# A change to a kernel

A Trainium2 kernel in raw Bass. Each change is traced through the code before it is run; then its result is given, and at the end why.

## The inputs

From the reference program:

~~~python
kernel_name = 'mk_conv_preact_d2_conv_nchw64_r2_a839ab'
~~~

The reference program's inputs, by name, type and shape:

~~~text
x: float32 [32, 32, 56, 56]
L0_conv_weight: float32 [32, 3136, 288]
L0_conv_bias: float32 [32, 3136]
L1_conv_W_emb: float32 [32, 32]
L1_conv_b_emb: float32 [32]
L1_conv_W_att: float32 [64, 1]
L1_conv_b_att: float32 [1]
L1_conv_W_conv: float32 [64, 32]
L1_conv_b_conv: float32 [32]
L1_conv_gamma: float32 [32]
L1_conv_beta: float32 [32]
~~~

## The kernel

This version passes the check below. Parts that the changes do not touch are left out, as marked.

~~~python
from contextlib import ExitStack
import concourse.bass as bass
# ... lines 3 to 8 stand in the diff
BATCH, C, H, W = 32, 32, 56, 56
N = H * W
K = 3
IN_DIM = C * K * K
NEIGHBOURS = 16
P = 128
PER = P // C
GROUPS = BATCH // PER
# ... lines 17 to 22 left out
QN = N // PER
QH = H // PER
ROWLEN = C + 1
TCOLS = 112
TSTEP = N // TCOLS
def gate(engine, sem, value, passed):
    engine.wait_ge(sem, value)
    engine.sem_inc(passed, 1)
def normalise_input(nc, x, xg):
    x_rows = x.rearrange("b c h w -> (b c) (h w)")
    with ExitStack() as stack:
        enter = stack.enter_context
# ... lines 35 to 38 left out
        std = enter(nc.sbuf_tensor("std", [P, 2], FP32))
        scale = enter(nc.sbuf_tensor("scale", [P, 2], FP32))
        shift = enter(nc.sbuf_tensor("shift", [P, 2], FP32))
        eps = enter(nc.sbuf_tensor("eps", [P, 1], FP32))
# ... lines 43 to 45 left out
        cleared = enter(nc.semaphore("n0_cleared"))
        chain = enter(nc.semaphore("n0_chain"))
# ... lines 48 to 52 left out
        stored0 = enter(nc.semaphore("n0_stored0"))
        stored1 = enter(nc.semaphore("n0_stored1"))
        block = enter(nc.Block())
        x_loaded = [x_loaded0, x_loaded1]
        stored = [stored0, stored1]
        x_free_credit = 2
        @block.gpsimd
        def _(pool):
            with pool.Fori(0, GROUPS // 2) as i:
                for par in range(2):
                    g = i * 2 + par
                    pool.wait_ge(normed, g + 1)
                    pool.dma_start(x_in[:, par, :], x_rows[bass.ds(g * P, P), :]).then_inc(x_loaded[par], 16)
# ... lines 66 to 114 left out
def convolve(nc, weight, xg, conv):
    SLOTS = 4
    AHEAD = 2
    CHUNKS = W // (2 * SLOTS)
    KC = K * C
    with ExitStack() as stack:
        enter = stack.enter_context
        windows = enter(nc.sbuf_tensor("windows", [KC, 2, PER, BATCH * WP], FP32))
        w_in = enter(nc.sbuf_tensor("w_in", [P, 2, SLOTS, IN_DIM], FP32))
        w_turned = enter(nc.sbuf_tensor("w_turned", [KC, 4, K * P], FP32))
        conv_sb = enter(nc.sbuf_tensor("conv_sb", [P, BATCH, QN], FP32))
        ident = enter(nc.sbuf_tensor("ident_c", [P, P], FP32))
        w_ps = enter(nc.psum_tensor("w_ps", [P, SLOTS, 512], FP32))
# ... lines 128 to 133 left out
        turned = enter(nc.semaphore("c_turned"))
# ... lines 135 to 138 left out
        passed = enter(nc.semaphore("c_passed"))
        block = enter(nc.Block())
# ... lines 141 to 173 left out
        def _(pool):
            nc.gpsimd.memset(ident[:], 0.0).then_inc(ident_ready, 1)
            pool.wait_ge(ident_ready, 1)
            nc.gpsimd.affine_select(out=ident[:], in_=ident[:], compare_op=ALU.not_equal, fill=1.0, base=0,
                                    pattern=[[-1, P]], channel_multiplier=1).then_inc(ident_ready, 1)
# ... lines 179 to 183 left out
            def turn(before, s, u):
                pe.wait_ge(wt_ready, before + (s + 1))
                for k in range(K):
                    last = nc.tensor.transpose(w_ps[0:KC, s, k * P:(k + 1) * P], w_in[:, u, s, k::K], ident[:])
                last.then_inc(turned, 1)
# ... lines 189 to 207 left out
        def _(act):
            act.sem_inc(wt_ready, WT_FREE)
            def body(row, before, j, r, u):
                if u is None:
                    return
                for s in range(SLOTS):
                    act.wait_ge(turned, before + (s + 1 + TURN_FREE))
                    act.wait_ge(multiplied, before + (s - SLOTS + 1 + MUL_FREE))
                    nc.scalar.activation(w_turned[:, s, :], w_ps[0:KC, s, 0:K * P], ACT.Copy).then_inc(wt_ready, 1)
            each_half(act, body)
# ... lines 218 to 231 left out
def prepare(nc, x, conv, bias, W_emb, W_att, feat, unit, base, half_sq, share, table):
# ... lines 233 to 239 left out
    with ExitStack() as stack:
        enter = stack.enter_context
# ... lines 242 to 252 left out
        halves = enter(nc.sbuf_tensor("halves", [P, 2 * PER], FP32))
        shares = enter(nc.sbuf_tensor("shares", [P, 2 * PER], FP32))
# ... lines 255 to 260 left out
        cleared = enter(nc.semaphore("p_cleared"))
        shares_made = enter(nc.semaphore("p_shares"))
        const_ready = enter(nc.semaphore("p_ready"))
        chain = enter(nc.semaphore("p_chain"))
# ... lines 265 to 282 left out
        block = enter(nc.Block())
        loaded, stored = [loaded0, loaded1], [stored0, stored1]
        mean, var, std, scale, shift, sumsq, norm, rnorm = range(8)
# ... lines 286 to 372 left out
        def _(act):
            act.wait_ge(const_ready, 1)
            with act.Fori(0, GROUPS // 2) as i:
                for par in range(2):
# ... lines 377 to 391 left out
                    nc.scalar.activation(squares[:, :], feat_sb[:, par, :], ACT.Square,
                                         scale=col(par, rnorm)).then_inc(squares_ready, 1)
# ... lines 394 to 403 left out
        def _(pe):
# ... lines 405 to 408 left out
            with pe.Fori(0, GROUPS // 2) as i:
                for par in range(2):
                    g = i * 2 + par
                    pe.wait_ge(feat_ready, g + 1)
                    for t in range(TBANKS):
# ... lines 414 to 417 left out
                        for k in range(t * TBANK, min((t + 1) * TBANK, TSTEP)):
                            at = (k - t * TBANK) * TW
                            last = nc.tensor.matmul(table_ps[0:TCOLS, t % TRING, at:at + TW],
# ... lines 421 to 431 left out
        def _(pool):
            pool.sem_inc(half_ready, 1)
            pool.sem_inc(table_ready, 1)
            pool.wait_ge(cleared, 1)
            nc.gpsimd.affine_select(out=to_table[:, :, 0:C], in_=to_table[:, :, 0:C], compare_op=ALU.not_equal, fill=1.0,
                                    base=0, pattern=[[-C, PER], [-1, C]], channel_multiplier=1).then_inc(cleared, 1)
            with pool.Fori(0, GROUPS // 2) as i:
                for par in range(2):
                    g = i * 2 + par
# ... lines 441 to 446 stand in the diff
LAST = N % P
# ... lines 448 to 455 stand in the diff
        here = at % PAIR
        self.par, self.ring, self.half, self.c = here % 2, here % RING, here // TILES, here % TILES
        self.group = self.c // Y_TILES
        self.group_par = (self.half * Y_GROUPS + self.group) % 2
    def count(self, rate=1, extra=0):
        return self.i * (PAIR * rate) + (self.at * rate + extra)
    def same_par(self, rate, extra=0):
        return self.i * (TILES * rate) + (self.at // 2 * rate + extra)
    def batch(self, rate=1, extra=0):
        return self.i * (2 * rate) + (self.at // TILES * rate + extra)
    def pair(self, rate, extra=0):
        return self.i * rate + (self.at // PAIR * rate + extra)
    def groups(self, extra=0):
        return self.i * (2 * Y_GROUPS) + (self.at // TILES * Y_GROUPS + self.group + extra)
# ... lines 470 to 476 stand in the diff
    def begins_group(self):
        return self.c % Y_TILES == 0
    def ends_group(self):
        return self.c % Y_TILES == Y_TILES - 1 or self.c == TILES - 1
def each_step(engine, body):
    def fixed(s):
        body(lambda lag: Tile(0, s - lag) if 0 <= s - lag < ALL else None)
    for s in range(-1, STORE_LAG):
        fixed(s)
    with engine.Fori(0, BATCH // 2 - 1) as i:
        for k in range(PAIR):
# ... lines 488 to 508 stand in the diff
    NEVER = -3.0e38
    MARGIN = 1.0e12
# ... lines 511 to 528 stand in the diff
        found = enter(nc.sbuf_tensor("found", [P, 2, PARTS, H8], FP32))
        rest = enter(nc.sbuf_tensor("rest", [P, PARTS * H8], FP32))
        weight8 = enter(nc.sbuf_tensor("weight8", [P, PARTS, H8], FP32))
        best = enter(nc.sbuf_tensor("best", [P, NEIGHBOURS], FP32))
        bound = enter(nc.sbuf_tensor("bound", [P, 2], FP32))
        bound_low = enter(nc.sbuf_tensor("bound_low", [P, 2], FP32))
        over = enter(nc.sbuf_tensor("over", [P, 2], FP32))
        under = enter(nc.sbuf_tensor("under", [P, 2], FP32))
        margin = enter(nc.sbuf_tensor("margin", [P, 2], FP32))
# ... lines 538 to 544 stand in the diff
        ident = enter(nc.sbuf_tensor("ident_a", [P, P], FP32))
        emb_bias = enter(nc.sbuf_tensor("emb_bias", [C + 1, 1], FP32))
        spread = enter(nc.sbuf_tensor("spread", [C + 1, P], FP32))
        att_own = enter(nc.sbuf_tensor("att_own", [C + 1, 1], FP32))
        att_other = enter(nc.sbuf_tensor("att_other", [C + 1, 1], FP32))
        att_bias = enter(nc.sbuf_tensor("att_bias", [P, 1], FP32))
        y_own = enter(nc.sbuf_tensor("y_own", [KD, C], FP32))
        y_agg = enter(nc.sbuf_tensor("y_agg", [P, C], FP32))
        ps = enter(nc.psum_tensor("psum", [P, 8 * BANK], FP32))
        cleared = enter(nc.semaphore("a_cleared"))
        const_loaded = enter(nc.semaphore("a_const"))
        spread_ready = enter(nc.semaphore("a_spread"))
        bias_made = enter(nc.semaphore("a_bias"))
        bias_ready = enter(nc.semaphore("a_bias_ready"))
# ... lines 559 to 566 stand in the diff
        rises_ready = enter(nc.semaphore("a_rises"))
        logits_ready = enter(nc.semaphore("a_logits"))
        doubt_ready = enter(nc.semaphore("a_doubt"))
# ... lines 570 to 577 stand in the diff
        turned_act = enter(nc.semaphore("a_turned_act"))
        turned_dve = enter(nc.semaphore("a_turned_dve"))
        summed = enter(nc.semaphore("a_summed"))
        agg_ready = enter(nc.semaphore("a_agg"))
        feat0 = enter(nc.semaphore("a_feat0"))
        feat1 = enter(nc.semaphore("a_feat1"))
        y_made = enter(nc.semaphore("a_y_made"))
# ... lines 585 to 604 stand in the diff
                sp.dma_start(att_own[C:C + 1, :], b_att.rearrange("(k o) -> k o", o=1)).then_inc(const_loaded, 16)
                sp.dma_start(att_other[0:C, :], W_att[C:2 * C, :]).then_inc(const_loaded, 16)
                sp.dma_start(y_own[0:C, :], W_conv[0:C, :]).then_inc(const_loaded, 16)
# ... lines 608 to 654 stand in the diff
            pe.sem_inc(scored, SCORED_FREE)
            pe.sem_inc(summed, SUMMED_FREE)
            pe.sem_inc(y_made, FEAT_FREE)
            pe.wait_ge(const_loaded, 16 * (6 + PER))
            pe.wait_ge(spread_ready, 1)
            nc.tensor.matmul(ps[:, 0:1], spread[:], att_own[:], start=True, stop=False)
            nc.tensor.matmul(ps[:, 0:1], spread[:], att_other[:], start=False, stop=True).then_inc(bias_made, 1)
# ... lines 662 to 679 stand in the diff
                    gate(pe, doubts_in, t.count(), pe_passed)
                nc.tensor.matmul(ps[0:1, FLAG:FLAG + 1], above[:], ones[:], start=True, stop=True).then_inc(doubts_made, 1)
            def turn(t, g):
                begun = not (isinstance(t.i, int) and t.at == 0)
# ... lines 684 to 693 stand in the diff
                    j = g * GROUP + u
                    width = min(P, N - j * P)
                    last = nc.tensor.transpose(ps[0:width, bank + u * P:bank + (u + 1) * P],
                                               masked[:, t.ring, j * P:j * P + width], ident[:])
                last.then_inc(turned, 1)
# ... lines 699 to 708 stand in the diff
                                            turned_sb[0:width, t.par, j, :], start=j < PER, stop=j + PER >= TILES)
                    if j + PER >= TILES:
                        last.then_inc(summed, 1)
            def convolve_1x1(t):
                gate(pe, agg_ready, t.count(1, 1), pe_passed)
                gate(pe, feat_in[t.group_par], t.same_group_par(16, 16), pe_passed)
                gate(pe, y_in, t.groups(Y_FREE), pe_passed)
                width = t.group_at()[1]
                first = Y_TILES * P - width if t.c < TILES - 1 else P - width
                out = ps[Y0:Y0 + C, Y_BANK:Y_BANK + width]
# ... lines 719 to 759 stand in the diff
                act.wait_ge(bias_ready, 1)
                act.wait_ge(batch_in[t.half], t.pair(16 * LOADS, 16 * LOADS))
                nc.scalar.activation(own[:, t.half, 0:TILES - 1], rows[:, t.half, 0:TILES - 1, C], ACT.Identity,
                                     bias=att_bias[:, 0:1]).then_inc(own_ready, 1)
# ... lines 764 to 792 stand in the diff
                                     accum_out=total[:, t.par:t.par + 1]).then_inc(exp_ready, 1)
# ... lines 794 to 800 stand in the diff
            def body(tile):
# ... lines 802 to 837 stand in the diff
                nc.vector.memset(over[:, k:k + 1], 1.0 + (k + 1) * TINY).then_inc(chain, 1)
# ... lines 839 to 848 stand in the diff
                instruction.then_inc(chain, 1)
                steps[0] += 1
                return steps[0]
# ... lines 852 to 860 left out
            def settle_doubts(t):
                dve.wait_ge(doubts_made, t.count(1, 1))
# ... lines 863 to 867 left out
                with dve.If(in_doubt > 0):
                    nc.vector.match_replace(s, best[:, 0:H8], s, NEVER).then_inc(chain, 1)
                    dve.wait_ge(chain, n + 1)
                    nc.vector.max(best[:, H8:NEIGHBOURS], s).then_inc(chain, 1)
                    dve.wait_ge(chain, n + 2)
                    nc.vector.match_replace(s, best[:, H8:NEIGHBOURS], s, NEVER).then_inc(chain, 1)
                    dve.wait_ge(chain, n + 3)
                    nc.vector.tensor_scalar(s, s, -1.0, None, ALU.mult).then_inc(chain, 1)
                    nc.vector.memset(bound[:], 1.0e38).then_inc(chain, 1)
                with dve.Else():
# ... lines 878 to 905 stand in the diff
                dve.wait_ge(y_stored[t.group_par], t.same_group_par(16, 16))
                width = t.group_at()[1]
                nc.vector.tensor_copy(y_sb[Y0:Y0 + C, t.group_par, 0:width], ps[Y0:Y0 + C, Y_BANK:Y_BANK + width]).then_inc(y_in, 1)
            def body(tile):
# ... lines 910 to 953 stand in the diff
                clear_chain()
            each_step(dve, body)
def normalise_output(nc, y, base, gamma, beta, out):
# ... lines 957 to 959 left out
    with ExitStack() as stack:
        enter = stack.enter_context
# ... lines 962 to 969 left out
        cleared = enter(nc.semaphore("o_cleared"))
        const_loaded = enter(nc.semaphore("o_const"))
        average_ready = enter(nc.semaphore("o_average"))
        chain = enter(nc.semaphore("o_chain"))
# ... lines 974 to 980 left out
        stored = [enter(nc.semaphore(f"o_s{g}")) for g in range(GROUPS)]
        block = enter(nc.Block())
        mean, second, dev, std, scale, shift, eps, var = range(8)
# ... lines 984 to 986 left out
        def _(sp):
            for b in range(PER):
                for i, src in enumerate((gamma, beta)):
                    sp.dma_start(affine[C * b:C * (b + 1), i:i + 1], src.rearrange("(c o) -> c o", o=1)).then_inc(const_loaded, 16)
            for g in range(GROUPS):
                sp.dma_start(y_all[:, g, :], y_rows[g * P:(g + 1) * P, :]).then_inc(y_loaded[g], 16)
            for g in range(GROUPS):
                if g >= 4:
                    sp.wait_ge(stored[g - 4], 16)
                sp.dma_start(base_sb[:, g % 4, :], base_rows[g * P:(g + 1) * P, :]).then_inc(base_loaded[g], 16)
        @block.gpsimd
        def _(pool):
            nc.gpsimd.memset(average[:], 0.0).then_inc(average_ready, 1)
            for n, d in enumerate(range(1 - PER, PER)):
                pool.wait_ge(average_ready, n + 1)
                nc.gpsimd.affine_select(out=average[:], in_=average[:], compare_op=ALU.not_equal, fill=1.0 / PER,
                                        base=C * d, pattern=[[-1, P]], channel_multiplier=1).then_inc(average_ready, 1)
            for g in range(GROUPS):
                pool.wait_ge(added, g + 1)
                pool.dma_start(out_rows[g * P:(g + 1) * P, :], y_all[:, g, :]).then_inc(stored[g], 16)
            for g in range(GROUPS):
                pool.wait_ge(stored[g], 16)
# ... lines 1009 to 1045 left out
        def _(pe):
            pe.wait_ge(average_ready, 2 * PER)
            pe.wait_ge(cleared, 1)
            nc.tensor.matmul(average_ps[:, 0:1], average[:], moments[:, 0:1], start=True, stop=True).then_inc(averaged, 1)
            pe.wait_ge(cleared, 2)
            nc.tensor.matmul(average_ps[:, 1:2], average[:], col(second), start=True, stop=True).then_inc(averaged, 1)
        @block.scalar
        def _(act):
            act.wait_ge(cleared, 3)
            nc.scalar.activation(col(std), col(var), ACT.Sqrt, bias=col(eps)).then_inc(std_ready, 1)
            act.wait_ge(coef_ready, 1)
            for g in range(GROUPS):
                nc.scalar.activation(y_all[:, g, :], y_all[:, g, :], ACT.Relu, bias=col(shift), scale=col(scale)).then_inc(relu_ready, 1)
def build(nc, x, weight, bias, W_emb, b_emb, W_att, b_att, W_conv, b_conv, gamma, beta, out):
    xg = nc.dram_tensor("xg", [C, HP, BATCH, WP], FP32).ap()
# ... lines 1061 to 1071 stand in the diff
_OUTS = [((BATCH, C, H, W), "float32")]
def kernel(**inputs):
    import numpy as _np
# ... lines 1075 to 1089 left out
~~~

## The check

Each version is built for the chip and then run in the instruction-level simulator with its race detector on. The run must end, and the outputs must be finite and agree with the reference within bounds. A version can fail by a data race, a semaphore race, a deadlock, NaN or inf, wrong values, a read of memory that it has not written, or a refusal by the build. The simulator fills memory that was never written with NaN and refuses most reads of bytes that still belong to an earlier tile. The race detector takes semaphore waits and drains, with what follows from them, as order. Queue order serves between TensorE's matmuls and transposes, except in the row-tile case below; on another engine it does not order a compute instruction's write after an earlier compute instruction's read, whatever the distance. It also counts as data races, when nothing orders them, two engines on one PSUM bank and 32-partition quadrant, reads included; two matmuls from different row tiles of one tiling mode into one bank and quadrant; and two Pool instructions in which different Q7 cores both read or both write the same 16 partitions, the cores being counted from each operand's start partition. A wait on an engine's compute instruction covers its earlier compute instructions. Most reads of SBUF or PSUM bytes last written under another tensor's name are refused, padding included.

## Change 1, to the kernel above

~~~diff
--- before.py
+++ after.py
@@ -3,6 +3,7 @@
 from concourse import mybir
 FP32 = mybir.dt.float32
 U32 = mybir.dt.uint32
+BF16 = mybir.dt.bfloat16
 ALU = mybir.AluOpType
 ACT = mybir.ActivationFunctionType
 AX = mybir.AxisListType
@@ -441,6 +442,36 @@
                     pool.wait_ge(stored[par], (i + 1) * (16 * STORES))
                     pool.dma_start(x1_sb[:, par, :], conv_rows[bass.ds(g * P, P), :]).then_inc(loaded[par], 16)
                     pool.dma_start(x_sb[:, par, :], x_rows[bass.ds(g * P, P), :]).then_inc(loaded[par], 16)
+def split_halves(nc, half_sq, pieces):
+    COLS = BATCH * N // P
+    with ExitStack() as stack:
+        enter = stack.enter_context
+        whole = enter(nc.sbuf_tensor("whole", [P, COLS], FP32))
+        left = enter(nc.sbuf_tensor("left", [P, 2, COLS], FP32))
+        piece = enter(nc.sbuf_tensor("piece", [P, 3, COLS], BF16))
+        loaded = enter(nc.semaphore("s_loaded"))
+        chain = enter(nc.semaphore("s_chain"))
+        cut = enter(nc.semaphore("s_cut"))
+        stored = enter(nc.semaphore("s_stored"))
+        block = enter(nc.Block())
+        @block.sync
+        def _(sp):
+            sp.dma_start(whole[:, :], half_sq.rearrange("(p n) -> p n", p=P)).then_inc(loaded, 16)
+            for k in range(3):
+                sp.wait_ge(cut, k + 1)
+                sp.dma_start(pieces[k, :].rearrange("(p n) -> p n", p=P), piece[:, k, :]).then_inc(stored, 16)
+            sp.wait_ge(stored, 48)
+        @block.vector
+        def _(dve):
+            dve.wait_ge(loaded, 16)
+            here = whole[:, :]
+            for k in range(3):
+                nc.vector.tensor_copy(piece[:, k, :], here).then_inc(cut, 1)
+                if k < 2:
+                    dve.wait_ge(cut, k + 1)
+                    nc.vector.tensor_tensor(left[:, k, :], here, piece[:, k, :], ALU.subtract).then_inc(chain, 1)
+                    dve.wait_ge(chain, k + 1)
+                    here = left[:, k, :]
 TILES = -(-N // P)
 PAIR = 2 * TILES
 ALL = BATCH * TILES
@@ -448,8 +479,9 @@
 RING = 5
 Y_TILES = 4
 Y_GROUPS = -(-TILES // Y_TILES)
-Y_LAG = 5
-STORE_LAG = 7
+SUM_LAG = 4
+Y_LAG = 6
+STORE_LAG = 8
 class Tile:
     def __init__(self, i, at):
         self.i, self.at = i, at
@@ -470,7 +502,8 @@
     def same_group_par(self, rate, extra=0):
         return self.i * (Y_GROUPS * rate) + ((self.at // TILES * Y_GROUPS + self.group) // 2 * rate + extra)
     def queries(self):
-        return bass.ds(self.batch(N, min(self.c * P, N - P)), P)
+        first = min(self.c * P, N - P)
+        return slice(first, first + P)
     def group_at(self):
         first = self.group * Y_TILES * P
         return first, min(Y_TILES * P, N - first)
@@ -488,21 +521,21 @@
             body(lambda lag: Tile(i, STORE_LAG + k - lag))
     for s in range(STORE_LAG + ALL - PAIR, ALL + STORE_LAG):
         fixed(s)
-def attend(nc, feat, unit, half_sq, share, table, W_emb, b_emb, W_att, b_att, W_conv, b_conv, y):
+def attend(nc, feat, unit, pieces, share, table, W_emb, b_emb, W_att, b_att, W_conv, b_conv, y):
     BANK = 512
-    RT = 2
     SCH = 392
-    QUAD = 4 * SCH
-    F1 = 64
+    QUAD = PER * SCH
     KD = C + 1
+    PIECES = 3
+    KP = C * (PER - 1) + PIECES
     H8 = NEIGHBOURS // 2
     PART = 224
     PARTS = N // PART
     EARLY = PARTS // 2
+    POOL_COLS = N // 2
     GROUP = 4
     T_GROUPS = -(-TILES // GROUP)
-    ACT_GROUPS = 4
-    DVE_GROUPS = T_GROUPS - ACT_GROUPS
+    ACT_GROUPS = T_GROUPS - 1
     T_BANK, SUM_BANK, Y_BANK = 4 * BANK, 6 * BANK, 7 * BANK
     FLAG = Y_BANK + BANK - 1
     Y0 = 32
@@ -511,18 +544,19 @@
     TINY = 2.0 ** -22
     OWN = TILES
     STEEP = 1.0 - SLOPE
-    LOADS = 8
+    LOADS = 2 * PER + 4
+    SCORED, SUMMED = 2 * PER, PER
     with ExitStack() as stack:
         enter = stack.enter_context
-        queries = enter(nc.sbuf_tensor("queries", [F1 + KD, 2, P], FP32))
-        points = enter(nc.sbuf_tensor("points", [F1 + KD, 2, N], FP32))
+        points = enter(nc.sbuf_tensor("points", [P, 2, N], FP32))
+        halves = enter(nc.sbuf_tensor("halves_a", [KP, 2, N], BF16))
+        minus = enter(nc.sbuf_tensor("minus", [KP, P], BF16))
         shares = enter(nc.sbuf_tensor("shares_a", [P, 2, N], FP32))
         rows = enter(nc.sbuf_tensor("rows", [P, 2, TILES + 1, ROWLEN], FP32))
         own = enter(nc.sbuf_tensor("own", [P, 2, TILES + 1], FP32))
         masked = enter(nc.sbuf_tensor("masked", [P, RING, N], FP32))
         scores = enter(nc.sbuf_tensor("scores", [P, 2, N], FP32))
         turned_sb = enter(nc.sbuf_tensor("turned_sb", [P, 2, TILES, P], FP32))
-        barred = enter(nc.sbuf_tensor("barred", [P, N], FP32))
         top = enter(nc.sbuf_tensor("top", [P, 1], FP32))
         minus_top = enter(nc.sbuf_tensor("minus_top", [P, 2], FP32))
         total = enter(nc.sbuf_tensor("total", [P, 2], FP32))
@@ -538,7 +572,8 @@
         above = enter(nc.sbuf_tensor("above", [P, 1], FP32))
         doubts = enter(nc.sbuf_tensor("doubts", [1, 1], U32))
         ones = enter(nc.sbuf_tensor("ones", [P, 1], FP32))
-        inverse = enter(nc.sbuf_tensor("inverse", [P, P], FP32))
+        inverse = enter(nc.sbuf_tensor("inverse", [P, 2], FP32))
+        inverse_sb = enter(nc.sbuf_tensor("inverse_sb", [P, P], FP32))
         agg = enter(nc.sbuf_tensor("agg", [P, 2, Y_TILES * P], FP32))
         own_feat = enter(nc.sbuf_tensor("own_feat", [KD, 2, Y_TILES * P], FP32))
         y_sb = enter(nc.sbuf_tensor("y_sb", [Y0 + C, 2, Y_TILES * P], FP32))
@@ -559,8 +594,6 @@
         ident_ready = enter(nc.semaphore("a_ident"))
         batch0 = enter(nc.semaphore("a_batch0"))
         batch1 = enter(nc.semaphore("a_batch1"))
-        staged0 = enter(nc.semaphore("a_staged0"))
-        staged1 = enter(nc.semaphore("a_staged1"))
         scored = enter(nc.semaphore("a_scored"))
         scores_in = enter(nc.semaphore("a_scores_in"))
         own_ready = enter(nc.semaphore("a_own"))
@@ -570,8 +603,9 @@
         doubts_made = enter(nc.semaphore("a_doubts_made"))
         doubts_in = enter(nc.semaphore("a_doubts_in"))
         masked_ready = enter(nc.semaphore("a_masked"))
-        bound_ready = enter(nc.semaphore("a_bound"))
-        barred_ready = enter(nc.semaphore("a_barred"))
+        inverse_ready = enter(nc.semaphore("a_inverse"))
+        inverse_made = enter(nc.semaphore("a_inverse_made"))
+        inverse_in = enter(nc.semaphore("a_inverse_in"))
         top_ready = enter(nc.semaphore("a_top"))
         exp_ready = enter(nc.semaphore("a_exp"))
         turned = enter(nc.semaphore("a_turned"))
@@ -585,20 +619,20 @@
         y_in = enter(nc.semaphore("a_y_in"))
         y_stored0 = enter(nc.semaphore("a_y_stored0"))
         y_stored1 = enter(nc.semaphore("a_y_stored1"))
+        sp_passed = enter(nc.semaphore("a_sp_passed"))
         pe_passed = enter(nc.semaphore("a_pe_passed"))
         dve_passed = enter(nc.semaphore("a_dve_passed"))
         chain = enter(nc.semaphore("a_chain"))
         block = enter(nc.Block())
-        batch_in, staged, feat_in, y_stored = [batch0, batch1], [staged0, staged1], [feat0, feat1], [y_stored0, y_stored1]
-        SCORED_FREE, SUMMED_FREE, LOGITS_FREE, Y_FREE, FEAT_FREE = 4, 4, 1, 1, 2
-        half_row, share_row = (t.rearrange("(o n) -> o n", o=1) for t in (half_sq, share))
+        batch_in, feat_in, y_stored = [batch0, batch1], [feat0, feat1], [y_stored0, y_stored1]
+        SCORED_FREE, SUMMED_FREE, MASKED_FREE, Y_FREE, FEAT_FREE = 1, 1, 1, 1, 2
         def score_columns(n):
             return slice(n * SCH, (n + 1) * SCH)
         @block.sync
         def _(sp):
             for par in range(2):
                 sp.sem_inc(y_stored[par], 16)
-            sp.wait_ge(cleared, 8)
+            sp.wait_ge(cleared, 6)
             with nc.allow_non_contiguous_dma(reason="a few small weights"):
                 sp.dma_start(emb_bias[0:C, :], b_emb.rearrange("(k o) -> k o", o=1)).then_inc(const_loaded, 16)
                 sp.dma_start(att_own[0:C, :], W_att[0:C, :]).then_inc(const_loaded, 16)
@@ -608,47 +642,61 @@
                 sp.dma_start(y_own[C:C + 1, :], b_conv.rearrange("(o k) -> o k", o=1)).then_inc(const_loaded, 16)
                 for b in range(PER):
                     sp.dma_start(y_agg[C * b:C * (b + 1), :], W_conv[C:2 * C, :]).then_inc(const_loaded, 16)
-            def stage_queries(t, used):
-                if used is not None:
-                    sp.wait_ge(scored, used.count(4, SCORED_FREE + 4))
-                for r in range(RT):
-                    sp.dma_start(queries[F1 * r:F1 * r + C, t.par, :], unit[:, t.queries()]).then_inc(staged[t.par], 16)
+            def load_batch(b, half):
+                cols = bass.ds(b * N, N)
+                for r in range(PER):
+                    sp.dma_start(points[C * r:C * (r + 1), half, :], unit[:, cols]).then_inc(batch_in[half], 16)
+                    sp.dma_start(halves[C * r:C * r + PIECES, half, :], pieces[:, cols]).then_inc(batch_in[half], 16)
+                sp.dma_start(shares[:, half, :], share[cols].partition_broadcast(P)).then_inc(batch_in[half], 16)
+                with nc.allow_non_contiguous_dma(reason="a table row for each partition"):
+                    sp.dma_start(rows[:, half, 0:TILES - 1, :],
+                                 table[bass.ds(b * N, N - LAST), :].rearrange("(k p) c -> p k c", p=P)).then_inc(batch_in[half], 16)
+                    sp.dma_start(rows[0:LAST, half, TILES - 1, :],
+                                 table[bass.ds(b * N + (N - LAST), LAST), :]).then_inc(batch_in[half], 16)
+                    sp.dma_start(rows[:, half, OWN, :], table[bass.ds(b * N + (N - P), P), :]).then_inc(batch_in[half], 16)
+            def next_batch(t):
+                gate(sp, scored, t.batch(SCORED * TILES, SCORED_FREE), sp_passed)
+                gate(sp, masked_ready, t.batch(TILES, MASKED_FREE), sp_passed)
+                gate(sp, summed, t.batch(SUMMED * TILES, SUMMED_FREE), sp_passed)
+                load_batch(t.batch(1, 1), 1 - t.half)
             def load_features(t):
-                sp.wait_ge(y_made, t.groups(FEAT_FREE - 1))
+                gate(sp, y_made, t.groups(FEAT_FREE - 1), sp_passed)
                 first, width = t.group_at()
                 sp.dma_start(own_feat[0:C, t.group_par, 0:width],
                              feat[:, bass.ds(t.batch(N, first), width)]).then_inc(feat_in[t.group_par], 16)
             def store_y(t):
-                sp.wait_ge(y_in, t.groups(Y_FREE + 1))
+                gate(sp, y_in, t.groups(Y_FREE + 1), sp_passed)
                 first, width = t.group_at()
                 sp.dma_start(y[bass.ds(t.batch(), 1), :, first:first + width].rearrange("o c n -> (o c) n"),
                              y_sb[Y0:Y0 + C, t.group_par, 0:width]).then_inc(y_stored[t.group_par], 16)
             def body(tile):
-                if tile(-2):
-                    stage_queries(tile(-2), tile(0))
-                if tile(3) and tile(3).begins_group():
-                    load_features(tile(3))
+                here = tile(0)
+                if here and here.c == 7 and not (isinstance(here.i, int) and here.at > ALL - TILES):
+                    next_batch(here)
+                if tile(SUM_LAG) and tile(SUM_LAG).begins_group():
+                    load_features(tile(SUM_LAG))
                 if tile(STORE_LAG) and tile(STORE_LAG).ends_group():
                     store_y(tile(STORE_LAG))
-            stage_queries(Tile(0, 0), None)
+            load_batch(0, 0)
             each_step(sp, body)
             for par in range(2):
                 sp.wait_ge(y_stored[par], 16 + 16 * (BATCH * Y_GROUPS // 2))
         @block.gpsimd
         def _(pool):
-            pool.wait_ge(cleared, 8)
+            pool.wait_ge(cleared, 6)
             nc.gpsimd.affine_select(out=ident[:], in_=ident[:], compare_op=ALU.not_equal, fill=1.0, base=0,
                                     pattern=[[-1, P]], channel_multiplier=1).then_inc(ident_ready, 1)
-            def add_slope(t):
+            def add_slope(t, passed):
                 pool.wait_ge(rises_ready, t.count(1, 1))
+                if passed is not None:
+                    pool.wait_ge(masked_ready, passed.count(1, MASKED_FREE + 1))
+                width = POOL_COLS // 2
                 for k in range(2):
-                    part = slice(k * (N // 2), (k + 1) * (N // 2))
-                    m = masked[:, t.ring, part]
-                    nc.gpsimd.tensor_tensor(m, m, shares[:, t.half, part], ALU.add).then_inc(logits_ready, 1)
+                    m = masked[:, t.ring, k * width:(k + 1) * width]
+                    nc.gpsimd.tensor_tensor(m, m, shares[:, t.half, k * width:(k + 1) * width], ALU.add).then_inc(logits_ready, 1)
             def body(tile):
                 if tile(0):
-                    add_slope(tile(0))
-            pool.sem_inc(logits_ready, LOGITS_FREE)
+                    add_slope(tile(0), tile(1))
             each_step(pool, body)
         @block.tensor
         def _(pe):
@@ -662,18 +710,18 @@
             pe.wait_ge(bias_ready, 1)
             pe.wait_ge(ident_ready, 1)
             def score(t, quad):
-                if quad == 0:
-                    gate(pe, staged[t.par], t.same_par(16 * RT, 16 * RT), pe_passed)
-                    if t.c == 0:
-                        gate(pe, batch_in[t.half], t.pair(16 * LOADS, 16 * LOADS), pe_passed)
+                if quad == 0 and t.c == 0:
+                    gate(pe, batch_in[t.half], t.pair(16 * LOADS, 16 * LOADS), pe_passed)
                 if not (isinstance(t.i, int) and t.at == 0 and quad == 0):
                     gate(pe, scores_in, t.count(2, quad), pe_passed)
-                for u in range(4):
-                    n, r = quad * 4 + u, F1 * (u % RT)
-                    last = nc.tensor.matmul(ps[:, u * BANK:u * BANK + SCH], queries[r:r + KD, t.par, :],
-                                            points[r:r + KD, t.half, score_columns(n)], start=True, stop=True)
-                    if u >= 2:
-                        last.then_inc(scored, 1)
+                for r in range(PER):
+                    at = (quad * PER + r) * SCH
+                    nc.tensor.matmul(ps[:, r * BANK:r * BANK + SCH], points[C * r:C * (r + 1), t.half, t.queries()],
+                                     points[C * r:C * (r + 1), t.half, at:at + SCH], start=True, stop=False)
+                for r in range(PER):
+                    at = (quad * PER + r) * SCH
+                    nc.tensor.matmul(ps[:, r * BANK:r * BANK + SCH], minus[C * r:C * r + PIECES, :],
+                                     halves[C * r:C * r + PIECES, t.half, at:at + SCH], start=False, stop=True).then_inc(scored, 1)
             def add_doubts(t):
                 gate(pe, doubt_ready, t.count(1, 1), pe_passed)
                 if not (isinstance(t.i, int) and t.at == 0):
@@ -684,10 +732,11 @@
                 if g == 0:
                     gate(pe, exp_ready, t.count(1, 1), pe_passed)
                     if begun:
-                        gate(pe, turned_dve, t.count(DVE_GROUPS), pe_passed)
-                elif g >= ACT_GROUPS + 2:
-                    gate(pe, turned_dve, t.count(DVE_GROUPS, g - 1 - ACT_GROUPS), pe_passed)
-                elif g >= 2:
+                        gate(pe, turned_dve, t.count(), pe_passed)
+                elif g == 1:
+                    if begun:
+                        gate(pe, turned_act, t.count(ACT_GROUPS), pe_passed)
+                else:
                     gate(pe, turned_act, t.count(ACT_GROUPS, g - 1), pe_passed)
                 bank = T_BANK + g % 2 * BANK
                 for u in range(min(GROUP, TILES - g * GROUP)):
@@ -699,10 +748,12 @@
             def aggregate(t):
                 if not (isinstance(t.i, int) and t.at == 0):
                     gate(pe, agg_ready, t.count(), pe_passed)
-                nc.tensor.matmul(ps[:, SUM_BANK + P:SUM_BANK + 2 * P], total[:, t.par:t.par + 1].to_broadcast([P, P]), ident[:],
-                                 start=True, stop=True)
+                gate(pe, inverse_ready, t.count(1, 1), pe_passed)
+                nc.tensor.matmul(ps[:, SUM_BANK + P:SUM_BANK + 2 * P], inverse[:, t.par:t.par + 1].to_broadcast([P, P]), ident[:],
+                                 start=True, stop=True).then_inc(inverse_made, 1)
                 gate(pe, turned_act, t.count(ACT_GROUPS, ACT_GROUPS), pe_passed)
-                gate(pe, turned_dve, t.count(DVE_GROUPS, DVE_GROUPS), pe_passed)
+                gate(pe, turned_dve, t.count(1, 1), pe_passed)
+                gate(pe, inverse_in, t.count(1, 1), pe_passed)
                 for j in range(TILES):
                     width, q = min(P, N - j * P), C * (j % PER)
                     last = nc.tensor.matmul(ps[q:q + C, SUM_BANK:SUM_BANK + P], rows[0:width, t.half, j, 0:C],
@@ -719,41 +770,28 @@
                 nc.tensor.matmul(out, y_agg[:], agg[:, t.group_par, first:first + width], start=True, stop=False)
                 nc.tensor.matmul(out, y_own[:], own_feat[:, t.group_par, 0:width], start=False, stop=True).then_inc(y_made, 1)
             def body(tile):
+                past, coming = tile(3), tile(-1)
                 if tile(1):
                     add_doubts(tile(1))
-                if tile(Y_LAG) and tile(Y_LAG).ends_group():
-                    convolve_1x1(tile(Y_LAG))
-                past, coming = tile(3), tile(-1)
-                if past:
-                    turn(past, 0)
                 if coming:
                     score(coming, 0)
                 if past:
-                    for g in range(1, ACT_GROUPS):
+                    turn(past, 0)
+                    turn(past, 1)
+                if tile(SUM_LAG):
+                    aggregate(tile(SUM_LAG))
+                if tile(Y_LAG) and tile(Y_LAG).ends_group():
+                    convolve_1x1(tile(Y_LAG))
+                if past:
+                    for g in range(2, T_GROUPS - 1):
                         turn(past, g)
                 if coming:
                     score(coming, 1)
                 if past:
-                    for g in range(ACT_GROUPS, T_GROUPS):
-                        turn(past, g)
-                    aggregate(past)
+                    turn(past, T_GROUPS - 1)
             each_step(pe, body)
         @block.scalar
         def _(act):
-            def load_batch(b, half):
-                cols = bass.ds(b * N, N)
-                for r in range(RT):
-                    act.dma_start(points[F1 * r:F1 * r + C, half, :], unit[:, cols]).then_inc(batch_in[half], 16)
-                    act.dma_start(points[F1 * r + C:F1 * r + KD, half, :], half_row[:, cols]).then_inc(batch_in[half], 16)
-                act.dma_start(shares[:, half, :], share[cols].partition_broadcast(P)).then_inc(batch_in[half], 16)
-                with nc.allow_non_contiguous_dma(reason="a table row for each partition"):
-                    act.dma_start(rows[:, half, 0:TILES - 1, :],
-                                  table[bass.ds(b * N, N - LAST), :].rearrange("(k p) c -> p k c", p=P)).then_inc(batch_in[half], 16)
-                    act.dma_start(rows[0:LAST, half, TILES - 1, :],
-                                  table[bass.ds(b * N + (N - LAST), LAST), :]).then_inc(batch_in[half], 16)
-                    act.dma_start(rows[:, half, OWN, :], table[bass.ds(b * N + (N - P), P), :]).then_inc(batch_in[half], 16)
-            act.wait_ge(cleared, 8)
-            load_batch(0, 0)
             act.wait_ge(bias_made, 1)
             nc.scalar.activation(att_bias[:], ps[:, 0:1], ACT.Copy, scale=STEEP).then_inc(bias_ready, 1)
             def begin_batch(t):
@@ -764,29 +802,24 @@
                 nc.scalar.activation(own[:, t.half, TILES:TILES + 1], rows[:, t.half, TILES:TILES + 1, C], ACT.Identity,
                                      bias=att_bias[:, 0:1]).then_inc(own_ready, 1)
                 act.wait_ge(own_ready, t.batch(2, 2))
-            def next_batch(t):
-                act.wait_ge(scored, t.batch(4 * TILES, SCORED_FREE))
-                act.wait_ge(logits_ready, t.batch(2 * TILES, LOGITS_FREE))
-                act.wait_ge(summed, t.batch(4 * TILES, SUMMED_FREE))
-                load_batch(t.batch(1, 1), 1 - t.half)
-            def logits(t, used):
+            def rise(t, used):
                 if used is not None:
                     act.wait_ge(turned, used.count(T_GROUPS, T_GROUPS))
                 at = t.c if t.c < TILES - 1 else OWN
                 nc.scalar.activation(masked[:, t.ring, :], shares[:, t.half, :], ACT.Relu, bias=own[:, t.half, at:at + 1],
                                      scale=STEEP / SLOPE).then_inc(rises_ready, 1)
-            def bar(t, used):
-                act.wait_ge(bound_ready, t.count(1, 1))
+            def copy_scores(t, quad, used):
+                act.wait_ge(scored, t.count(SCORED, SCORED_FREE + PER * (quad + 1)))
                 if used is not None:
-                    act.wait_ge(masked_ready, used.count(1, 1))
-                nc.scalar.activation(barred[:], scores[:, t.par, :], ACT.Relu, bias=bound[:, 0:1], scale=-1.0).then_inc(barred_ready, 1)
-            def copy_scores(t, quad, used):
-                act.wait_ge(scored, t.count(4, SCORED_FREE + 2 * (quad + 1)))
+                    act.wait_ge(masked_ready, used.count(1, MASKED_FREE + 1))
+                nc.scalar.activation(scores[:, t.par, quad * QUAD:(quad + 1) * QUAD].rearrange("p (a b) -> p a b", b=SCH),
+                                     ps[:, 0:PER * BANK].rearrange("p (a b) -> p a b", b=BANK)[:, :, 0:SCH],
+                                     ACT.Copy).then_inc(scores_in, 1)
+            def copy_inverse(t, used):
+                act.wait_ge(inverse_made, t.count(1, 1))
                 if used is not None:
-                    act.wait_ge(barred_ready, used.count(1, 1))
-                nc.scalar.activation(scores[:, t.par, quad * QUAD:(quad + 1) * QUAD].rearrange("p (a b) -> p a b", b=SCH),
-                                     ps[:, 0:4 * BANK].rearrange("p (a b) -> p a b", b=BANK)[:, :, 0:SCH],
-                                     ACT.Copy).then_inc(scores_in, 1)
+                    act.wait_ge(agg_ready, used.count(1, 1))
+                nc.scalar.activation(inverse_sb[:], ps[:, SUM_BANK + P:SUM_BANK + 2 * P], ACT.Copy).then_inc(inverse_in, 1)
             def exponentiate(t):
                 act.wait_ge(top_ready, t.count(1, 1))
                 nc.scalar.activation(masked[:, t.ring, :], masked[:, t.ring, :], ACT.Exp, bias=minus_top[:, t.par:t.par + 1],
@@ -794,7 +827,7 @@
             def copy_turned(t, g, used):
                 act.wait_ge(turned, t.count(T_GROUPS, g + 1))
                 if g == 0 and used is not None:
-                    act.wait_ge(summed, used.count(4, SUMMED_FREE + 4))
+                    act.wait_ge(summed, used.count(SUMMED, SUMMED_FREE + SUMMED))
                 bank = T_BANK + g % 2 * BANK
                 nc.scalar.activation(turned_sb[:, t.par, g * GROUP:(g + 1) * GROUP, :].rearrange("p a b -> p (a b)"),
                                      ps[:, bank:bank + BANK], ACT.Copy).then_inc(turned_act, 1)
@@ -802,36 +835,36 @@
                 here, past, coming = tile(0), tile(3), tile(-1)
                 if past:
                     copy_turned(past, 0, tile(5))
+                    copy_turned(past, 1, None)
+                if tile(SUM_LAG):
+                    copy_inverse(tile(SUM_LAG), tile(SUM_LAG + 1))
                 if tile(2):
                     exponentiate(tile(2))
                 if past:
-                    copy_turned(past, 1, None)
-                if tile(1):
-                    bar(tile(1), tile(2))
+                    copy_turned(past, 2, None)
+                if here:
+                    if here.c == 0:
+                        begin_batch(here)
+                    rise(here, tile(RING))
                 if past:
-                    copy_turned(past, 2, None)
+                    copy_turned(past, 3, None)
                 if coming:
                     copy_scores(coming, 0, tile(1))
                 if past:
-                    copy_turned(past, 3, None)
-                if here:
-                    if here.c == 0:
-                        begin_batch(here)
-                    logits(here, tile(RING))
+                    copy_turned(past, 4, None)
+                    copy_turned(past, 5, None)
                 if coming:
                     copy_scores(coming, 1, None)
-                if here and here.c == 6 and not (isinstance(here.i, int) and here.at > ALL - TILES):
-                    next_batch(here)
             each_step(act, body)
         @block.vector
         def _(dve):
             dve.sem_inc(y_in, Y_FREE)
+            dve.sem_inc(masked_ready, MASKED_FREE)
             for t, value in ((ident, 0.0), (emb_bias, 1.0), (att_own, 0.0), (att_other, 0.0)):
                 nc.vector.memset(t[:], value).then_inc(cleared, 1)
             nc.vector.memset(spread[:], 1.0).then_inc(chain, 1)
             nc.vector.memset(ones[:], 1.0).then_inc(cleared, 1)
-            for r in range(RT):
-                nc.vector.memset(queries[F1 * r + C:F1 * r + KD, :, :], -1.0).then_inc(cleared, 1)
+            nc.vector.memset(minus[:], -1.0).then_inc(chain, 1)
             nc.vector.memset(own_feat[C:KD, :, :], 1.0).then_inc(cleared, 1)
             nc.vector.memset(weight8[:], 1.0).then_inc(chain, 1)
             for k in range(2):
@@ -839,10 +872,10 @@
                 nc.vector.memset(under[:, k:k + 1], 1.0 - (k + 1) * TINY).then_inc(chain, 1)
                 nc.vector.memset(margin[:, k:k + 1], (k + 1) * MARGIN).then_inc(chain, 1)
             dve.wait_ge(const_loaded, 16 * (6 + PER))
-            dve.wait_ge(chain, 8)
+            dve.wait_ge(chain, 9)
             nc.vector.memset(weight8[:, :, H8 - 1:H8], float(NEIGHBOURS)).then_inc(chain, 1)
             nc.vector.tensor_scalar(spread[:], spread[:], emb_bias[:, 0:1], None, ALU.mult).then_inc(spread_ready, 1)
-            dve.wait_ge(chain, 9)
+            dve.wait_ge(chain, 10)
             dve.sem_clear(chain)
             steps = [0]
             def step(instruction):
@@ -878,28 +911,33 @@
                     dve.sem_inc(chain, 5)
                 steps[0] += 5
                 dve.wait_ge(chain, steps[0])
-                dve.sem_inc(bound_ready, 1)
-            def mask(t):
-                dve.wait_ge(logits_ready, t.count(2, LOGITS_FREE + 2))
-                gate(dve, barred_ready, t.count(1, 1), dve_passed)
+            def bar(t):
+                low, high = scores[:, t.par, 0:POOL_COLS], scores[:, t.par, POOL_COLS:N]
+                step(nc.vector.tensor_scalar(low, low, bound[:, 0:1], 0.0, ALU.subtract, ALU.min))
+                return step(nc.vector.scalar_tensor_tensor(high, high, bound[:, 0:1], shares[:, t.half, POOL_COLS:N],
+                                                           ALU.subtract, ALU.min))
+            def mask(n, t):
+                gate(dve, logits_ready, t.count(2, 2), dve_passed)
+                dve.wait_ge(chain, n)
                 m = masked[:, t.ring, :]
-                nc.vector.tensor_tensor_reduce(m, m, barred[:], 1.0, NEVER, ALU.subtract, ALU.max, top[:, 0:1]).then_inc(masked_ready, 1)
+                nc.vector.tensor_tensor_reduce(m, m, scores[:, t.par, :], 1.0, NEVER, ALU.add, ALU.max, top[:, 0:1]).then_inc(masked_ready, 1)
             def negate_top(t):
-                dve.wait_ge(masked_ready, t.count(1, 1))
+                dve.wait_ge(masked_ready, t.count(1, MASKED_FREE + 1))
                 nc.vector.tensor_scalar(minus_top[:, t.par:t.par + 1], top[:], -1.0, None, ALU.mult).then_inc(top_ready, 1)
-            def copy_turned(t, g):
-                dve.wait_ge(turned, t.count(T_GROUPS, g + 1))
-                bank, count = T_BANK + g % 2 * BANK, min(GROUP, TILES - g * GROUP)
-                width = P if count == GROUP else LAST
-                nc.vector.tensor_copy(turned_sb[0:width, t.par, g * GROUP:g * GROUP + count, :].rearrange("p a b -> p (a b)"),
-                                      ps[0:width, bank:bank + count * P]).then_inc(turned_dve, 1)
+            def copy_turned(t):
+                dve.wait_ge(turned, t.count(T_GROUPS, T_GROUPS))
+                bank = T_BANK + ACT_GROUPS % 2 * BANK
+                nc.vector.tensor_copy(turned_sb[0:LAST, t.par, TILES - 1, :], ps[0:LAST, bank:bank + P]).then_inc(turned_dve, 1)
             def invert_total(t):
-                dve.wait_ge(summed, t.count(4, SUMMED_FREE + 4))
-                return step(nc.vector.reciprocal(inverse[:], ps[:, SUM_BANK + P:SUM_BANK + 2 * P]))
-            def normalise(n, t):
-                dve.wait_ge(chain, n)
+                dve.wait_ge(exp_ready, t.count(1, 1))
+                nc.vector.reciprocal(inverse[:, t.par:t.par + 1], total[:, t.par:t.par + 1]).then_inc(inverse_ready, 1)
+            def normalise(t):
+                dve.wait_ge(summed, t.count(SUMMED, SUMMED_FREE + SUMMED))
+                gate(dve, inverse_in, t.count(1, 1), dve_passed)
+                if t.begins_group():
+                    gate(dve, y_made, t.groups(FEAT_FREE - 1), dve_passed)
                 at = t.c % Y_TILES * P
-                nc.vector.tensor_tensor(agg[:, t.group_par, at:at + P], ps[:, SUM_BANK:SUM_BANK + P], inverse[:],
+                nc.vector.tensor_tensor(agg[:, t.group_par, at:at + P], ps[:, SUM_BANK:SUM_BANK + P], inverse_sb[:],
                                         ALU.mult).then_inc(agg_ready, 1)
             def copy_y(t):
                 dve.wait_ge(y_made, t.groups(FEAT_FREE + 1))
@@ -910,44 +948,36 @@
                 here, before, past = tile(0), tile(1), tile(3)
                 if here:
                     search(here, 0)
+                if past:
+                    invert_total(past)
                 if tile(Y_LAG + 1) and tile(Y_LAG + 1).ends_group():
                     copy_y(tile(Y_LAG + 1))
                 if before:
                     settle_doubts(before)
+                    mask(bar(before), before)
                 if here:
                     n = search(here, 1)
                     found_all = found[:, here.par, :, :].rearrange("p a b -> p (a b)")
                 if before:
-                    mask(before)
+                    negate_top(before)
                 if here:
                     dve.wait_ge(chain, n)
                     n = step(nc.vector.max(best[:, 0:H8], found_all))
-                if before:
-                    negate_top(before)
-                if past:
-                    copy_turned(past, ACT_GROUPS)
+                if tile(SUM_LAG):
+                    normalise(tile(SUM_LAG))
                 if here:
                     dve.wait_ge(chain, n)
                     n = step(nc.vector.match_replace(rest[:], best[:, 0:H8], found_all, NEVER))
-                if tile(4):
-                    inverted = invert_total(tile(4))
-                if here:
-                    dve.wait_ge(chain, n)
-                    n = step(nc.vector.max(best[:, H8:NEIGHBOURS], rest[:]))
                 if past:
-                    copy_turned(past, ACT_GROUPS + 1)
+                    copy_turned(past)
                 if here:
                     last = best[:, NEIGHBOURS - 1:NEIGHBOURS]
                     dve.wait_ge(chain, n)
+                    n = step(nc.vector.max(best[:, H8:NEIGHBOURS], rest[:]))
+                    dve.wait_ge(chain, n)
                     n = step(nc.vector.scalar_tensor_tensor(bound_low[:], over[:], last, margin[:], ALU.mult, ALU.subtract))
-                if tile(4):
-                    normalise(inverted, tile(4))
-                if here:
                     dve.wait_ge(chain, n)
                     n = step(nc.vector.scalar_tensor_tensor(bound[:], under[:], last, bound_low[:], ALU.mult, ALU.min))
-                if past:
-                    copy_turned(past, ACT_GROUPS + 2)
-                if here:
                     dve.wait_ge(chain, n)
                     nc.vector.scalar_tensor_tensor(rest[:], found_all, bound[:, 1:2], weight8[:].rearrange("p a b -> p (a b)"),
                                                    ALU.is_ge, ALU.mult, accum_out=above[:, 0:1]).then_inc(doubt_ready, 1)
@@ -1061,11 +1091,13 @@
     conv, base, y = (nc.dram_tensor(name, [BATCH, C, N], FP32).ap() for name in ("conv", "base", "y"))
     feat, unit = (nc.dram_tensor(name, [C, BATCH * N], FP32).ap() for name in ("feat", "unit"))
     half_sq, share = (nc.dram_tensor(name, [BATCH * N], FP32).ap() for name in ("half_sq", "share"))
+    pieces = nc.dram_tensor("pieces", [3, BATCH * N], BF16).ap()
     table = nc.dram_tensor("table", [BATCH * N, ROWLEN], FP32).ap()
     normalise_input(nc, x, xg)
     convolve(nc, weight, xg, conv)
     prepare(nc, x, conv, bias, W_emb, W_att, feat, unit, base, half_sq, share, table)
-    attend(nc, feat, unit, half_sq, share, table, W_emb, b_emb, W_att, b_att, W_conv, b_conv, y)
+    split_halves(nc, half_sq, pieces)
+    attend(nc, feat, unit, pieces, share, table, W_emb, b_emb, W_att, b_att, W_conv, b_conv, y)
     normalise_output(nc, y, base, gamma, beta, out)
 _INS = ["x", "L0_conv_weight", "L0_conv_bias", "L1_conv_W_emb", "L1_conv_b_emb", "L1_conv_W_att", "L1_conv_b_att",
         "L1_conv_W_conv", "L1_conv_b_conv", "L1_conv_gamma", "L1_conv_beta"]
~~~

### Trace

1. Hunks in order.
- `BF16` is added.
- `split_halves` is a new block: `whole`, `left`, `piece`, and semaphores loaded, chain, cut, stored.
- `SUM_LAG` 4, `Y_LAG` 6 and `STORE_LAG` 8 are set; `queries()` becomes a static slice.
- `attend` constants: `PIECES`, `KP` 99, `POOL_COLS` 1568, `ACT_GROUPS` 6, `LOADS` 12, `SCORED` 8, `SUMMED` 4.
- Tensors: `halves_a`, `minus`, `inverse_sb` arrive; `inverse` shrinks; `queries` and `barred` go.
- Semaphores: staged, bound and barred go; the inverse trio and `sp_passed` arrive.
- SP now loads batches; Pool adds shares to half the columns.
- PE: score uses four row tiles, turn gates change, aggregate broadcasts the reciprocal and runs one step later.
- ACT: `bar` goes, `copy_inverse` arrives, and six turned groups are copied.
- DVE: `bar`, `mask`, `invert_total`, `normalise`, one `copy_turned`, and a new order.
- `build` adds `pieces` and a call.

2. `split_halves`. COLS = 32·3136/128 = 784. For k=0 `piece[0]` is copied and `cut` becomes 1; DVE waits for 1, subtracts, then waits `chain` 1. k=1 repeats with 2 and 2; k=2 only copies. SP waits `cut` k+1 before each store and ends with `wait_ge(stored, 48)`, the sum of all three stores. Both residual subtractions are exact, so three pieces carry about 24 bits.

3. Startup counts. `cleared` receives ident, emb_bias, att_own, att_other, ones, own_feat: 6, as SP and Pool wait. `chain` receives spread, minus, weight8 and two trips of over, under, margin: 9; the weight8 patch gives 10. Is `minus` ordered for PE? PE waits `spread_ready`, a later DVE instruction that covers the memset.

4. Space in `attend`. `halves_a` adds 12,544 bytes, equal to the removed `barred`; `queries` leaves while `inverse_sb` replaces the old `inverse` size. No growth of note.

5. Score. For r=0..3, `points[32r:32r+32]` writes bank r with start; then `minus[32r:32r+3]` with `halves` ends bank r. Do different row tiles share a bank? Row tile r always uses bank r, in both quads. Four open groups sit in four banks, so no `first_mm` clears another's bits. The Trainium skill's TensorE page allows row starts 0, 32, 64 and 96. `halves` is read only on partitions 32r..32r+2, which the DMAs write. Columns at `(quad*4+r)*392` end at 3136. For c=24 the query slice starts at min(3072, 3008)=3008, matching `rows[..., OWN]`.

6. Score counts. Each quad adds 4, so tile 0 gives 1+4 and 1+8; `copy_scores` waits `t.count(8, 1 + 4*(quad+1))`. Quad 0 of tile t waits scores_in 2t and quad 1 waits 2t+1, so ACT's reads of banks 0–3 finish before PE overwrites them. The bias column in bank 0 is closed by `bias_ready`.

7. Batch loads. 4·2+1+3 = 12 DMAs, `LOADS` 12. `next_batch` runs at c==7: s=7 loads batch 1; loop k=24 has at=32, half 1, loading 2i+2 into half 0; k=49 has at=57, half 0, batch 2i+2, loading 2i+3 into half 1. At i=14 that is batch 31; tile 782 is excluded by `here.at > ALL - TILES`. Readers of the old half: PE score by `scored` ≥ 200b+1; aggregate by `summed` ≥ 100b+1; ACT, Pool and the new DVE read of `shares` by `masked_ready` ≥ 25b+1, since the mask waits for logits and for `bar`'s chain value. `own` follows through `batch_in`.

8. Half the columns skip Pool: are the values right? Low columns become rise+share+min(score−bound,0). High columns become rise+min(score−bound, share). A chosen score lies above `bound[:,0:1]` by about MARGIN=1e12, so the minimum is the share. An unchosen one lies below by at least a margin, because the doubt count tests the two-margin `bound[:,1:2]`. In a doubted tile chosen scores are 3e38 against a bound of 1e38, and the difference is 2e38. Both forms agree, provided the shares stay far below 1e12.

9. In-place `bar`. It writes `scores` after DVE searches; `settle_doubts` ends with `dve.wait_ge(chain, steps[0])`, covering them. It reads `bound`, rewritten later in the step; `mask` waits n from `bar` first. `top` is rewritten by the next mask: `negate_top` precedes the `max` into `best`, whose chain wait covers it. ACT overwrites scores[par] only after `masked_ready` of tile t−2.

10. Pool and logits. Pool tile t waits rises t+1 and, except at tile 0, `masked_ready` t+1 for tile t−1's mask (one free credit). Mask t waits logits 2t+2. Pool's t comes before mask t, so no cycle. ACT's rise of high columns reaches DVE through Pool's wait.

11. Turned banks. T_GROUPS 7. Turn 0 reuses the even bank after `turned_dve` ≥ t, turn 1 the odd bank after `turned_act` ≥ 6t, turn g≥2 after 6t+g−1. DVE copies group 6, 64 rows, even bank; ACT's group 4 left that bank by turn 6's gate, and group 5 is in the odd bank. `turned_sb` WAR: ACT waits summed of tile(5), and DVE has already waited `normalise` of a later tile.

12. SUM_BANK. PE waits `agg_ready` t, then `inverse_ready`, writes columns 128–255, and increments `inverse_made`. ACT copies. Could the sum matmuls meet ACT's read in that bank? `gate(pe, inverse_in, t.count(1, 1), pe_passed)` stands before them. DVE reads after `summed`; the next tile's broadcast waits for its `agg_ready`. The product is inv[n] on every partition. `inverse[par]` is rewritten only after `normalise` of t−2 waited `summed`. `total[par]` is rewritten by exp t after `top_ready` t, later on DVE than reciprocal t−2; `minus_top` has that step's `exp_ready` wait.

13. Deadlock walk at step s. PE: doubts s−1, score s+1 quad 0, turns 0 and 1 of s−3, aggregate s−4, convolve s−6, turns 2–5, quad 1, turn 6. ACT copies 0 and 1, then the inverse, so aggregate's wait is reachable. ACT copies 2 and 3 precede `copy_scores` quad 0, and turn 5 needs only copy 3. `copy_scores` waits mask s−1, which needs doubts and logits already issued. DVE's `normalise` needs aggregate s−4; its `copy_turned` needs turn 6, hence quad 0's copy, hence a mask already done. It closes.

14. Output groups. `normalise` of group G waits y_made ≥ G+1, with 2 free: groups to G−2 done. Batch edge: tile 25 at step 29 needs convolve of tile 23, on PE in step 29 after aggregate 25, with no need of the waiting normalise. Convolve of tile 24 at step 30 needs `copy_y` of 23, early in DVE step 30. Feature loads at lag 4 precede convolution at lag 6, and next_batch needs only PE step 25b+3. Loop trips: −1..7, 8..757, 758..807.

15. Operand rules: bf16 loads on SP do not cast; the DVE pair `high`/`shares` starts on partition 0; each matmul has one dtype, and PSUM adds in fp32. The clear of `chain` and the search body are in left-out lines.

16. Forecast: no fault is found. The riskiest access is ACT's read of the broadcast reciprocal in SUM_BANK beside PE's sums, closed by the `inverse_in` gate; next is the in-place `bar`, closed by chain and `masked_ready` waits. The version should pass.

Verdict before the run: it passes the check (chance of passing: 80 in 100).

### Result

The version passed the check. It also gave the right result on a Trainium2 chip.

## Why change 1 passed

A near version failed with a data race:

~~~text
RaceCondition: Single-core race (core 0)
WRITE(agg) without proper synchronization with prior op READ(agg) which is PE instruction #6905, but this WRITE is only synchronized with PE instructions through #6904.
Prior Instruction I-6168 :  PE Matmult out=[dt.float32@psum_set+134656:[[4096, 32], [1, 512]]] in=[dt.float32@agg_set+512:[[1024, 128], [1, 512]], dt.float32@y_agg_set:[[32, 128], [1, 32]]] start_tensor_calc=True stop_tensor_calc=False tile_size=(128, 32) tile_position=(0, 32) 
[cut]
~~~

From that version to this one:

~~~diff
--- before.py
+++ after.py
@@ -935,4 +935,6 @@
                 dve.wait_ge(summed, t.count(SUMMED, SUMMED_FREE + SUMMED))
                 gate(dve, inverse_in, t.count(1, 1), dve_passed)
+                if t.begins_group():
+                    gate(dve, y_made, t.groups(FEAT_FREE - 1), dve_passed)
                 at = t.c % Y_TILES * P
                 nc.vector.tensor_tensor(agg[:, t.group_par, at:at + P], ps[:, SUM_BANK:SUM_BANK + P], inverse_sb[:],
~~~

The tightest place is the double-buffered `agg`. Its slot follows `group_par`, and `normalise` now runs two steps before `convolve_1x1` (lag 4 against `Y_LAG = 6`).

At most groups the earlier `copy_y` wait on `y_made` already covers the reader. The batch edge is different, because the last group of a batch holds one tile. Group 5 of batch 0 ends at tile 23 and group 0 of batch 1 begins at tile 25. Both use slot 1: 5 % 2 and 7 % 2.

In step 29 PE aggregates tile 25, then convolves tile 23. DVE's wait on `summed` covers only the first, and `copy_y` for tile 23 comes in step 30. The line `gate(dve, y_made, t.groups(FEAT_FREE - 1), dve_passed)` asks for G+1 with 2 free, so the groups up to G−2 are convolved before the slot is rewritten.

The near version lacks exactly that gate. Its message shows a matmul reading `agg_set+512`, slot 1 at full width, one PE instruction beyond what the write was ordered with. That the pair is this batch edge is likely, since the message names no tile. The rule is the checker's ordering rule: a write needs a wait that covers another engine's earlier read. Before change 1, `copy_y` at lag 6 waited for `y_made` in step 29, ahead of `normalise`.

The trace in hindsight. The forecast was right. Step 14 decided it: `y_made` ≥ G+1 with 2 free gives groups up to G−2, and its batch edge, tile 25 in step 29 against the convolution of tile 23, recounts correctly. It tested that gate for deadlock and did not name `agg` as the buffer protected; step 16 ranked the `inverse_in` gate and the in-place `bar` as riskiest instead. The pass settles, for the checker, the row-tile and SUM_BANK questions of steps 5 and 12. Step 15 left the clear of `chain` and the search body to lines not printed.

To carry over. When a change moves a consumer to a later pipeline lag, recount every double-buffered slot it reads at the short last group of a batch, and find the wait that orders the next write after that read.
